# A change to a kernel

A Trainium2 kernel in raw Bass. Each change is traced through the code before it is run; then its result is given, and at the end why.

## The inputs

From the reference program:

~~~python
kernel_name = 'mk_conv_preact_d4_conv_nchw16_r4_758e38'
~~~

The reference program's inputs, by name, type and shape:

~~~text
x: float32 [8, 16, 128, 128]
L0_conv_weights: float32 [16, 16, 3, 3]
L0_conv_biases: float32 [16]
L2_conv_weight: float32 [16, 16, 3, 3]
L3_conv_K: float32 [3, 3, 16, 16]
~~~

## The kernel

This version passes the check below. Parts that the changes do not touch are left out, as marked.

~~~python
import concourse.bass as bass
import numpy as np
from concourse import mybir
from contextlib import ExitStack
B, C, H, W = 8, 16, 128, 128
G = 8
GC = C // G
EPS = 1e-5
TAPS = 3
WIN = 8
OUT_ROWS = WIN - TAPS + 1
NBLK = -(-H // OUT_ROWS)
LAST_ROW = H + 1 - WIN
OP = OUT_ROWS * C
FULL = (NBLK - 1) * OUT_ROWS
SPLIT_G = [(0, 4), (4, 4), (8, 4), (12, 4), (16, 4), (20, 2)]
NG = len(SPLIT_G)
WN = TAPS * OP
NMAT = 4
ROUNDS = C // (2 * NMAT)
NCHK = C // NMAT
STEPS = 5
K_IDENT = 0
K_SEL = K_IDENT + 128
K_RES = K_SEL + 128
K_TAP = K_RES + WN
K_HOT = K_TAP + TAPS * OUT_ROWS
K_EDGE = K_HOT + G
K_SHARE = K_EDGE + 4
K_ALL = K_SHARE + 4
def window_row(k):
    return OUT_ROWS * k - 1 if k < NBLK - 1 else LAST_ROW
# ... lines 33 to 35 left out
    row, ch = q // C, q % C
# ... lines 37 to 60 left out
    return c
def at(per, b, n=0):
    return b * per + n
def wait(eng, sem, value):
    if isinstance(value, int) and value <= 0:
        return
    eng.wait_ge(sem, value)
def build(nc, x, w0, b0, w2, w3, consts, y, rows_dram):
    f32, f32r = mybir.dt.float32, mybir.dt.float32r
    ALU, ACT, AX = mybir.AluOpType, mybir.ActivationFunctionType, mybir.AxisListType
    ctx = ExitStack()
    with ctx:
        def sb(name, shape, dt=f32):
            return ctx.enter_context(nc.sbuf_tensor(name, shape, dt))
        def pb(name, shape):
            return ctx.enter_context(nc.psum_tensor(name, shape, f32))
        def sem(name):
            return ctx.enter_context(nc.semaphore(name))
# ... lines 79 to 123 left out
            def __init__(self, name, own, host):
                self.name, self.base = name, own.base
                self.win, self.d, self.out, self.w, self.scaled = host.win, host.d, host.out, host.w, host.scaled
                self.col = sb(f"col_{name}", [128, 16])
                self.mv = sb(f"mv_{name}", [128, 2, 2])
                self.bn = sb(f"bn_{name}", [128, NBLK // 3 + 1, 6])
                self.s_stat, self.s_sum, self.s_ve, self.s_sd = own.s_stat, own.s_sum, own.s_ve, own.s_sd
                self.s_fix, self.s_w, self.s_dh, self.s_dl = own.s_fix, own.s_w, own.s_dh, own.s_dl
                self.s_acc, self.s_out, self.s_chain = own.s_acc, own.s_out, own.s_chain
        cA, cC = Conv("A", w0), Conv("C", w2)
        cD = Conv("D", w3, cA.d)
        cA1 = Lodger("A1", cA, cC)
        s_pad = sem("pad_C_ready")
# ... lines 137 to 139 left out
        DN = sb("DN", [H, C, W])
# ... lines 141 to 145 left out
        R = [[sb(f"R{s}{j}", [128, NMAT, 128]) for j in range(2)] for s in range(2)]
        V = [sb(f"V{ch}", [128, NMAT, 128]) for ch in range(NCHK)]
        U = [sb(f"U{ch}", [128, NMAT, 128]) for ch in range(NCHK)]
        sums = sb("sums", [128, 2, C])
        top = sb("top", [2 * C, 1])
        diag = sb("diag", [2 * C, 2 * C])
        norms = sb("norms", [128, C])
        scl = sb("scl", [128, 4, C])
        conv_ps = [pb(f"conv_ps{i}", [128, 4, W]) for i in range(2)]
        R_ps = [pb(f"R_ps{s}", [128, NMAT, 128]) for s in range(2)]
        V_ps = [pb(f"V_ps{s}", [128, NMAT, 128]) for s in range(2)]
        win_ps = pb("win_ps", [128, 512])
# ... lines 158 to 192 left out
        SP_X, POOL_X = (0, 1, 2, 5), (3, 4)
        SP_ROWS, POOL_ROWS = (0, 2, 3, 5), (1, 4)
        SP_Y, POOL_Y = (0, 2, 4, 5), (1, 3)
        def windows_of(groups):
            return sum(SPLIT_G[g][1] for g in groups)
# ... lines 198 to 203 left out
        def x1_moved(b):
            return at(16 * n_x1, b, -16 * n_x1_pool * (1 if isinstance(b, int) and b == 1 else 2))
        def load_x(eng, b, g):
# ... lines 207 to 209 left out
            if second:
                eng.wait_ge(s_zero, 2)
            else:
                wait(eng, cA.s_dl, at(NG, b - 1, g + 1))
            k0, kn = SPLIT_G[g]
            for k in range(k0, k0 + kn):
# ... lines 216 to 220 left out
        def rows_from_windows(eng, b, g, done=s_x1, first=0):
            if g == first:
                wait(eng, s_keep, at(1, b))
                wait(eng, s_U, at(NCHK, b - 1, 2))
            eng.wait_ge(cA.s_out, at(NG, b, g + 1))
            k0, kn = SPLIT_G[g]
            out = (cA1 if isinstance(b, int) and b == 1 else cA).out
            for k in range(k0, k0 + kn):
# ... lines 229 to 231 left out
                else:
                    first_row = FULL - (LAST_ROW + 1)
                    eng.dma_start(x1[FULL:H, :, :], out[first_row * C:OP, k, :]).then_inc(s_x1, 16)
        def store_x2(sp, b, ch):
            if ch == 0:
                wait(sp, cC.s_win, at(16 * n_x2, b))
            sp.wait_ge(s_x2, at(NCHK, b, ch + 1))
            cs = slice(NMAT * ch, NMAT * (ch + 1))
            sp.dma_start(rows_dram[1:H + 1, cs, :], x2[:, cs, :]).then_inc(s_xs, 16)
        def store_x2_edges(sp, b):
            sp.wait_ge(s_x2, at(NCHK, b, NCHK))
            sp.dma_start(rows_dram[0:1, :, :], x2[H - 1:H, :, :]).then_inc(s_xs, 16)
            sp.dma_start(rows_dram[H + 1:H + 2, :, :], x2[0:1, :, :]).then_inc(s_xs, 16)
        def load_x2(sp, b, g):
            if g == 0:
                wait(sp, cC.s_dl, at(NG, b))
                if isinstance(b, int) and b == 0:
                    sp.wait_ge(cA.s_dl, 2 * NG)
                sp.wait_ge(s_xs, at(16 * n_xs, b, 16 * n_xs))
            k0, kn = SPLIT_G[g]
            regular = min(kn, NBLK - 1 - k0)
            def windows(first_row, n):
                return bass.AP(tensor=rows_dram.tensor, offset=rows_dram.offset + first_row * C * W,
                               ap=[[W, WIN * C], [OUT_ROWS * C * W, n], [1, W]])
            sp.dma_start(cC.win[:, k0:k0 + regular, :], windows(OUT_ROWS * k0, regular)).then_inc(cC.s_win, 16)
            if regular < kn:
                sp.dma_start(cC.win[:, NBLK - 1:NBLK, :], windows(LAST_ROW + 1, 1)).then_inc(cC.s_win, 16)
        def windows_from_windows(sp, b):
            sp.wait_ge(cC.s_out, at(NG, b, NG))
            wait(sp, cD.s_dl, at(NG, b))
            o, w, last = cC.out, cD.win, NBLK - 1
            above = window_row(last) - OUT_ROWS * (last - 1)
            below = OUT_ROWS * last - (LAST_ROW + 1)
            sp.dma_start(w[C:C + OP, :, :], o[:, :, :]).then_inc(cD.s_win, 16)
            sp.dma_start(w[0:C, 1:last, :], o[OP - C:OP, 0:last - 1, :]).then_inc(cD.s_win, 16)
            sp.dma_start(w[0:C, last, :], o[above * C:(above + 1) * C, last - 1, :]).then_inc(cD.s_win, 16)
            sp.dma_start(w[(WIN - 1) * C:, 0:last - 1, :], o[0:C, 1:last, :]).then_inc(cD.s_win, 16)
            sp.dma_start(w[(WIN - 1) * C:, last - 1, :], o[below * C:(below + 1) * C, last, :])\
                .then_inc(cD.s_win, 16)
        TAIL = [(k0, k1, min(k1 // SPLIT_G[0][1] + 1, NG)) for k0, k1 in ((0, 9), (9, 18), (18, NBLK))]
        n_tail = [3, 3, 5]
        def windows_from_windows_last(sp):
            o, w, last = cC.out, cD.win, NBLK - 1
            wait(sp, cD.s_dl, at(NG, B - 1))
            for (k0, k1, groups), s in zip(TAIL, s_tail):
                sp.wait_ge(cC.s_out, at(NG, B - 1, groups))
                sp.dma_start(w[C:C + OP, k0:k1, :], o[:, k0:k1, :]).then_inc(s, 16)
                a0, a1 = max(k0, 1), min(k1, last)
                sp.dma_start(w[0:C, a0:a1, :], o[OP - C:OP, a0 - 1:a1 - 1, :]).then_inc(s, 16)
                b1 = min(k1, last - 1)
                sp.dma_start(w[(WIN - 1) * C:, k0:b1, :], o[0:C, k0 + 1:b1 + 1, :]).then_inc(s, 16)
            above = window_row(last) - OUT_ROWS * (last - 1)
            below = OUT_ROWS * last - (LAST_ROW + 1)
            sp.dma_start(w[0:C, last, :], o[above * C:(above + 1) * C, last - 1, :]).then_inc(s_tail[-1], 16)
            sp.dma_start(w[(WIN - 1) * C:, last - 1, :], o[below * C:(below + 1) * C, last, :])\
                .then_inc(s_tail[-1], 16)
        def store_y(sp, b, groups=range(NG), done=None):
            done = done or s_y
            def rows(lo, hi):
                return y[bass.ds(b, 1), :, lo:hi, :].rearrange("b c h w -> (b h) c w")
            wait(sp, s_ycol, at(1, b, 1))
            if 0 in groups:
                sp.dma_start(rows(H - 1, H), cC.out[OP - C:OP, NBLK - 1, :]).then_inc(s_yrow, 16)
            for g in groups:
                k0, kn = SPLIT_G[g]
                wait(sp, cD.s_out, at(NG, b, g + 1))
                for k in reversed(range(k0, k0 + kn)):
                    if k < NBLK - 1:
                        sp.dma_start(rows(OUT_ROWS * k, OUT_ROWS * (k + 1)), cD.out[:, k, :]).then_inc(done, 16)
                    else:
                        first = FULL - (LAST_ROW + 1)
                        sp.dma_start(rows(FULL, H - 1), cD.out[first * C:OP - C, k, :]).then_inc(done, 16)
        def newton(dve, link, inv, ve, sd, t1, t2):
            link(dve.reciprocal(t1, sd))
            link(dve.tensor_tensor(t2, t1, t1, ALU.mult))
            link(dve.tensor_tensor(t2, t2, ve, ALU.mult))
            link(dve.tensor_scalar(t2, t2, -0.5, 1.5, ALU.mult, ALU.add))
            link(dve.tensor_tensor(inv, t1, t2, ALU.mult))
        class Chain:
            def __init__(self, eng, s, per, b, done=0):
                self.eng, self.s, self.per, self.b, self.n = eng, s, per, b, done
            def __call__(self, ins):
                self.n += 1
                ins.then_inc(self.s, 1)
                self.eng.wait_ge(self.s, at(self.per, self.b, self.n))
        MEAN, NEG, VE, SD, T1, T2, INV, OUTB, DEV, ADD, SPARE, PART, SUM = 0, 1, 2, 3, 4, 5, 6, 7, 8, 10, 12, 13, 14
        def col(c, j, n=1, rows=128):
            return c.col[0:rows, j:j + n]
        NWIN_1, NWIN_2, NWIN_3 = 3, 8, 5
        NWIN = NWIN_1 + NWIN_2 + NWIN_3 + 2
        def is_tail(c, b):
            return c is cD and isinstance(b, int) and b == B - 1
        def shares(dve, link, c, b, main, last):
            rows, j = (OP, 2) if is_tail(c, b) else (128, 0)
            link(dve.tensor_tensor(col(c, PART, rows=rows), last, share[0:rows, j + 1:j + 2], ALU.mult))
            dve.scalar_tensor_tensor(col(c, SUM, rows=rows), main, share[0:rows, j:j + 1],
                                     col(c, PART, rows=rows), ALU.mult, ALU.add).then_inc(c.s_stat, 1)
        def win_stats_1(dve, c, b, *parts):
# ... lines 330 to 332 left out
            for part in parts:
# ... lines 334 to 339 left out
                    dve.wait_ge(c.s_win, at(16 * n, turn, 16 * n))
                for j in (range(3), range(3, 6), range(6, last))[part]:
                    if tail:
                        dve.wait_ge(cC.s_out, at(NG, b, (3 * j + 2) // SPLIT_G[0][1] + 1))
                    dve.bn_stats(c.bn[0:rows, j, :], src[:, 3 * j:3 * j + 3, :])
                if part == 2:
                    link = Chain(dve, c.s_chain, NWIN, b)
                    link(dve.bn_stats(c.bn[0:rows, last, :], src[:, NBLK - 1, :]))
                    dve.memset(col(c, SPARE), 0.0)
                    dve.bn_aggr(c.mv[0:rows, 0, :], c.bn[0:rows, 0:last, :])
# ... lines 350 to 380 left out
        def last_window(dve, c):
            return dve.tensor_scalar(c.win[:, NBLK - 1, :], c.win[:, NBLK - 1, :], edge_keep[:, 1:2],
                                     col(c, ADD + 1), ALU.mult, ALU.add)
        def win_stats_3(dve, c, b):
            link = Chain(dve, c.s_chain, NWIN, b, NWIN_1 + NWIN_2)
            dve.wait_ge(c.s_sum, at(2, b, 2))
            dve.tensor_scalar(col(c, VE), win_ps[:, 1:2], EPS, None, ALU.add).then_inc(c.s_ve, 1)
            dve.wait_ge(c.s_sd, at(1, b, 1))
            newton(dve, link, col(c, INV), col(c, VE), col(c, SD), col(c, T1), col(c, T2))
        def win_weights(dve, c, b):
            conv_weights(dve, Chain(dve, c.s_chain, NWIN, b, NWIN - 2), c, b, col(c, INV))
        def conv_weights(dve, link, c, b, inv):
            if c is not cA1:
                wait(dve, c.s_acc, at(NG, b))
            if c is cC and isinstance(b, int) and b == 0:
                dve.wait_ge(cA.s_acc, 2 * NG)
            link(dve.scalar_tensor_tensor(c.scaled[:, :], c.base[:, :], inv, residual, ALU.mult, ALU.add))
            link(dve.tensor_copy(c.w[:, 0, :], c.scaled[:, :]))
            dve.tensor_tensor(c.w[:, 1, :], c.scaled[:, :], c.w[:, 0, :].bitcast(f32), ALU.subtract)\
                .then_inc(c.s_w, 1)
        def low_parts(dve, c, b, g):
            k0, kn = SPLIT_G[g]
            dve.wait_ge(c.s_dh, at(NG, b, g + 1))
            dve.scalar_tensor_tensor(c.d[:, 1, k0:k0 + kn, 1:W + 1], c.win[:, k0:k0 + kn, :], col(c, MEAN),
                                     c.d[:, 0, k0:k0 + kn, 1:W + 1].bitcast(f32),
                                     ALU.subtract, ALU.subtract).then_inc(c.s_dl, 1)
        def high_parts(act, c, b, g):
            k0, kn = SPLIT_G[g]
            if c is cD:
                if isinstance(b, int) and b + 2 >= B:
                    act.wait_ge(cA.s_acc, at(NG, B))
                else:
                    act.wait_ge(cA.s_acc, at(NG, b + 2, g + 1))
            if is_tail(c, b) and g == 2:
                act.wait_ge(s_tail[1], 16 * n_tail[1])
            if is_tail(c, b) and g == 4:
                act.wait_ge(s_tail[2], 16 * n_tail[2])
            if is_tail(c, b) and g == 5:
                act.wait_ge(s_last, 1)
            if g == 0:
                act.wait_ge(c.s_fix, at(1, b, 1))
                if c is not cA1:
                    wait(act, c.s_acc, at(NG, b))
                if c is cC and isinstance(b, int) and b == 0:
                    act.wait_ge(cA.s_acc, 2 * NG)
                if c is cA:
                    wait(act, cD.s_acc, at(NG, b - 2))
                if c is cC:
                    act.wait_ge(c.s_win, at(16 * n_x2, b, 16 * n_x2))
            act.activation(c.d[:, 0, k0:k0 + kn, 1:W + 1], c.win[:, k0:k0 + kn, :], ACT.Identity,
                           bias=col(c, NEG)).then_inc(c.s_dh, 1)
        def win_mean(pe, c, b):
            rows = OP if is_tail(c, b) else 128
            pe.wait_ge(c.s_stat, at(2, b, 1))
            pe.matmul(win_ps[:, 0:1], same_group[0:rows, :], col(c, SUM, rows=rows), start=True, stop=True)\
                .then_inc(c.s_sum, 1)
        def win_var(pe, c, b):
            rows = OP if is_tail(c, b) else 128
            pe.wait_ge(c.s_stat, at(2, b, 2))
            pe.matmul(win_ps[:, 1:2], same_group[0:rows, :], col(c, SUM, rows=rows), start=True, stop=True)\
                .then_inc(c.s_sum, 1)
        NROW = 4 + 5
        def row_stats_1(dve, rows, s_bn, half):
            for g in range(half * G // 2, (half + 1) * G // 2):
                ins = dve.bn_stats(st[:, g, :], rows[:, GC * g:GC * (g + 1), :])
            if half == 1:
                ins.then_inc(s_bn, 1)
        def row_stats_2(dve, link, s_bn, s_sum, t, b):
            mean = t[:, 0, :]
            halves = st[:, :, :].rearrange("p g (a t) -> p (g a) t", t=3)
            dve.wait_ge(s_bn, at(2, b, 1))
            dve.wait_ge(s_sum, at(2, b, 1))
            link(dve.tensor_reduce(mean, row_ps[:, 0:2 * G].rearrange("p (g a) -> p g a", a=2), AX.X, ALU.add))
            d, sq = dev[:, 0, :], dev[:, 1, :]
            link(dve.tensor_tensor(d.rearrange("p (g a) -> p g a", a=2),
                                   halves[:, :, 1].rearrange("p (g a) -> p g a", a=2),
                                   mean.unsqueeze(2).broadcast_to([128, G, 2]), ALU.subtract))
            link(dve.scalar_tensor_tensor(sq, d, float(GC * W // 2), d, ALU.mult, ALU.mult))
            dve.tensor_tensor(sq, sq, halves[:, :, 2], ALU.add).then_inc(s_bn, 1)
        def row_stats_3(dve, link, s_sum, s_ve, t, b):
            dve.wait_ge(s_sum, at(2, b, 2))
            link(dve.tensor_reduce(t[:, 4, :], row_ps[:, 2 * G:4 * G].rearrange("p (g a) -> p g a", a=2),
                                   AX.X, ALU.add))
            dve.tensor_scalar(t[:, 2, :], t[:, 4, :], EPS, None, ALU.add).then_inc(s_ve, 1)
        def row_stats_4(dve, link, s_sd, t, b):
            dve.wait_ge(s_sd, at(1, b, 1))
            newton(dve, link, t[:, 1, :], t[:, 2, :], t[:, 3, :], t[:, 4, :], t[:, 5, :])
        def row_mean(pe, s_bn, s_sum, b):
            pe.wait_ge(s_bn, at(2, b, 1))
            pe.matmul(row_ps[:, 0:2 * G], ones_mean[:, :],
                      st[:, :, :].rearrange("p g (a t) -> p (g a) t", t=3)[:, :, 1],
                      start=True, stop=True).then_inc(s_sum, 1)
        def row_var(pe, s_bn, s_sum, b):
            pe.wait_ge(s_bn, at(2, b, 2))
            pe.matmul(row_ps[:, 2 * G:4 * G], ones_var[:, :], dev[:, 1, :], start=True, stop=True)\
                .then_inc(s_sum, 1)
        def conv_group(pe, c, b, g, prev, beside=False):
            k0, kn = SPLIT_G[g]
            if g == 0:
                pe.wait_ge(c.s_w, at(1, b, 1))
            pe.wait_ge(c.s_dl, at(NG, b, g + 1))
            if c is cC:
                pe.wait_ge(s_pad, at(NG, b, g + 1))
            if beside and g < 2:
                pe.wait_ge(s_V0, at(NCHK, b + 1, 2 + g + 1))
            elif g >= 2:
                pe.wait_ge(c.s_out, at(NG, b, g - 1))
            elif prev is not None:
                pe.wait_ge(prev[0].s_out, at(NG, prev[1], NG - 1 + g))
            n = 0
            for dx in range(TAPS):
                for wp, dp in ((0, 0), (0, 1), (1, 0)):
                    ins = pe.matmul(conv_ps[g % 2][0:OP, 0:kn, :], c.w[:, wp, dx * OP:(dx + 1) * OP],
                                    c.d[:, dp, k0:k0 + kn, dx:dx + W], start=n == 0, stop=n == 8)
                    n += 1
            ins.then_inc(c.s_acc, 1)
        def conv_out(act, c, b, g):
            k0, kn = SPLIT_G[g]
            act.wait_ge(c.s_acc, at(NG, b, g + 1))
            if g == 0:
                if c is cA and not (isinstance(b, int) and b == 0):
                    act.wait_ge(s_x1, x1_moved(b))
                if c is cC and isinstance(b, int) and b == 0:
                    act.wait_ge(s_x1, x1_moved(2))
                    act.wait_ge(s_x1_pool, 2 * 16 * n_x1_pool)
                if c is cC:
                    wait(act, cD.s_win, at(16 * n_x3, b))
                    wait(act, s_ycol, at(1, b))
                    wait(act, s_yrow, at(16, b))
                if c is cD:
                    wait(act, s_y, at(16 * n_y, b))
            wn = W - 1 if c is cD else W
            act.activation(c.out[:, k0:k0 + kn, 0:wn], conv_ps[g % 2][0:OP, 0:kn, 0:wn], ACT.Identity,
                           bias=col(c, OUTB, rows=OP)).then_inc(c.s_out, 1)
        def copy_column(pool, out, in_):
            p, *n = out.shape
            ones = ones_all[0:p, 0:int(np.prod(n))]
            if len(n) == 3:
                ones = ones.rearrange("p (a k o) -> p a k o", a=n[0], o=1)
            else:
                ones = ones.unsqueeze(2)
            return pool.tensor_tensor(out, in_, ones, ALU.mult)
        def y_column(pool, i):
            pool.wait_ge(cC.s_out, at(NG, i, NG))
            wait(pool, s_y, at(16 * n_y, i))
            copy_column(pool, cD.out[:, :, W - 1:W], cC.out[:, :, W - 1:W]).then_inc(s_ycol, 1)
        per_R = NCHK * (STEPS - 1)
        per_V = NCHK * (STEPS - 1)
        per_Vp = NCHK * STEPS
        T_ps = [V_ps[0], V_ps[1], conv_ps[0], conv_ps[1]]
        def n_R(r, k, s):
            return 2 * (STEPS - 1) * r + 2 * k + s + 1
        def n_Vp(r, k, s):
            return 2 * STEPS * r + 2 * k + s + 1
# ... lines 535 to 553 left out
        def pe_gram(pe, b, ch):
            s = ch % 2
            if ch >= 2:
                pe.wait_ge(s_R, at(per_R, b, n_R(0, STEPS - 2, s)))
            for m in range(NMAT):
                ins = pe.matmul(R_ps[s][:, m, :], DN[:, NMAT * ch + m, :], DN[:, NMAT * ch + m, :],
                                start=True, stop=True)
            ins.then_inc(s_Gr, 1)
        def pe_norms(pe, b, prev, nxt):
            wait(pe, s_x2, at(NCHK, b))
            for ch in range(NCHK):
                if ch == NCHK - 1:
                    pe_gram(pe, b, 0)
                pe.wait_ge(s_DN, at(NCHK, b, ch + 1))
                if ch >= 2:
                    if isinstance(b, int) and b < 2:
                        pe.wait_ge(cA.s_out, at(NG, 1, NG + ch - 3))
                    else:
                        pe.wait_ge(cD.s_out, at(NG, b - 2, NG + ch - 3))
                for m in range(NMAT):
                    ins = pe.transpose(T_ps[ch][:, m, :], DN[:, NMAT * ch + m, :], ident)
                ins.then_inc(s_T, 1)
            pe_gram(pe, b, 1)
            for g in range(NG):
                if nxt and prev and g == 1:
                    win_mean(pe, cA, b + 1)
                if prev:
                    conv_group(pe, cC, b - 1, g, None, True)
                if g == 2:
                    pe.wait_ge(s_abs, at(1, b, 1))
                    pe.transpose(row_ps[0:2 * C, 128:256], sums[:, :, :].rearrange("p a c -> p (a c)"), ident)\
                        .then_inc(s_nT, 1)
                if g == 3:
                    pe.wait_ge(s_dg, at(1, b, 1))
                    pe.matmul(row_ps[:, 256:256 + 2 * C], ones_all[0:2 * C, :], diag[:, :],
                              start=True, stop=True).then_inc(s_nB, 1)
        def pe_step(pe, b, r, k):
            for s in range(2):
                ch = 2 * r + s
                Rk = R[s][(k + r) % 2]
                if k == 0:
                    pe.wait_ge(s_R0, at(NCHK, b, ch + 1))
                    pe.wait_ge(s_V0, at(NCHK, b, ch + 1))
                    if r > 0:
                        pe.wait_ge(s_x2, at(NCHK, b, ch - 1))
                else:
                    pe.wait_ge(s_R, at(per_R, b, n_R(r, k - 1, s)))
                if k < STEPS - 1:
                    for m in range(NMAT):
                        ins = pe.matmul(R_ps[s][:, m, :], Rk[:, m, :], Rk[:, m, :], start=True, stop=True)
                    ins.then_inc(s_Rp, 1)
                elif r + 1 < ROUNDS:
                    pe_gram(pe, b, ch + 2)
                if k > 0:
                    pe.wait_ge(s_V, at(per_V, b, n_R(r, k - 1, s)))
                for m in range(NMAT):
                    ins = pe.matmul(V_ps[s][:, m, :], Rk[:, m, :], V[ch][:, m, :], start=True, stop=True)
                ins.then_inc(s_Vp, 1)
        def pe_cycle(pe, i, prev, nxt, nxt2):
            pe_norms(pe, i, prev, nxt)
            if nxt and prev:
                win_var(pe, cA, i + 1)
            for k in range(STEPS):
                pe_step(pe, i, 0, k)
            for g in range(NG):
                if prev and nxt:
                    conv_group(pe, cA, i + 1, g, (cC, i - 1))
                if prev and nxt and g == 2:
                    win_mean(pe, cD, i - 1)
                if prev and nxt and g == 4:
                    win_var(pe, cD, i - 1)
            for k in range(STEPS):
                pe_step(pe, i, 1, k)
# ... lines 627 to 631 left out
                    row_mean(pe, sB_bn, sB_sum, i + 1)
            if nxt:
                row_var(pe, sB_bn, sB_sum, i + 1)
            for g in range(NG):
                if prev:
                    conv_group(pe, cD, i - 1, g, (cA, i + 1) if nxt else (cC, i - 1))
                if g == 2:
                    row_mean(pe, sC_bn, sC_sum, i)
                if g == 3:
                    row_var(pe, sC_bn, sC_sum, i)
        def pe_end(pe):
            i = B - 1
            for g in range(NG):
                conv_group(pe, cC, i, g, (cD, i - 1))
            win_mean(pe, cD, i)
            win_var(pe, cD, i)
            for g in range(NG):
                conv_group(pe, cD, i, g, (cC, i))
        def act_sqrt(act, s_ve, s_sd, out, in_, b):
            act.wait_ge(s_ve, at(1, b, 1))
            act.activation(out, in_, ACT.Sqrt).then_inc(s_sd, 1)
        def act_norms(act, b, prev, nxt):
            for ch in range(NCHK):
                act.wait_ge(s_T, at(NCHK, b, ch + 1))
                act.activation(V[ch][:, :, :], T_ps[ch][:, :, :], ACT.Copy).then_inc(s_V0, 1)
            for g in range(NG):
                if prev and g < 2:
                    high_parts(act, cC, b - 1, 2 + 2 * g)
                    high_parts(act, cC, b - 1, 3 + 2 * g)
                if prev:
                    conv_out(act, cC, b - 1, g)
                if nxt and prev and g >= 3:
                    high_parts(act, cA, b + 1, g - 3)
        def act_step(act, b, r, k, s):
            act.wait_ge(s_Rp, at(per_R, b, n_R(r, k, s)))
            if k > 0:
                act.wait_ge(s_Vp, at(per_Vp, b, n_Vp(r, k - 1, s)))
            act.activation(R[s][(k + 1 + r) % 2][:, :, :], R_ps[s][:, :, :], ACT.Copy).then_inc(s_R, 1)
        def win_sqrt(act, c, b):
            act_sqrt(act, c.s_ve, c.s_sd, col(c, SD), col(c, VE), b)
        def keep_x1(act, b):
            wait(act, s_xs, at(16 * n_xs, b))
            c1 = NMAT * NCHK // 2
            act.activation(x2[:, c1:C, :], x1[:, c1:C, :], ACT.Copy).then_inc(s_keep, 1)
        def act_cycle(act, i, prev, nxt, nxt2):
# ... lines 677 to 685 left out
                    high_parts(act, cA, i + 1, 5)
                if k == 2:
                    keep_x1(act, i)
            for g in range(NG):
                if nxt and prev:
                    conv_out(act, cA, i + 1, g)
                if nxt and prev and g == 4:
                    win_sqrt(act, cD, i - 1)
            for k in range(STEPS - 1):
                act_step(act, i, 1, k, 0)
# ... lines 696 to 699 left out
                    if k >= 1:
                        high_parts(act, cD, i - 1, 2 * k - 2)
                        high_parts(act, cD, i - 1, 2 * k - 1)
            for g in range(NG):
                if prev:
                    conv_out(act, cD, i - 1, g)
                if nxt and g == 0:
                    act_sqrt(act, sB_ve, sB_sd, tB[:, 3, :], tB[:, 2, :], i + 1)
                if g == 3:
                    act_sqrt(act, sC_ve, sC_sd, tC[:, 3, :], tC[:, 2, :], i)
            high_parts(act, cC, i, 0)
            high_parts(act, cC, i, 1)
        def act_end(act):
            i = B - 1
            for g in range(2, NG):
                high_parts(act, cC, i, g)
            for g in range(NG):
                conv_out(act, cC, i, g)
            win_sqrt(act, cD, i)
            for g in range(NG):
                high_parts(act, cD, i, g)
            for g in range(NG):
                conv_out(act, cD, i, g)
        NROW_B = NROW + 1
        perB = NROW_B + 5
# ... lines 725 to 758 left out
        def dve_R0(dve, b, ch):
            s = ch % 2
            dve.wait_ge(s_Gr, at(NCHK, b, ch + 1))
            if ch >= 2:
                dve.wait_ge(s_Vp, at(per_Vp, b, n_Vp(0, STEPS - 2, s)))
            for m in range(NMAT):
                ins = dve.scalar_tensor_tensor(R[s][ch // 2][:, m, :], R_ps[s][:, m, :],
                                               scl[:, 1, NMAT * ch + m:NMAT * ch + m + 1], ident,
                                               ALU.mult, ALU.subtract)
            ins.then_inc(s_R0, 1)
# ... lines 769 to 789 left out
        def dve_rows_C_mean(dve, link, b):
            row_stats_2(dve, link, sC_bn, sC_sum, tC, b)
            link(dve.tensor_tensor(pick[:, 0, :], tC[:, 0, :], onehot, ALU.mult))
            link(dve.tensor_reduce(col(cC, MEAN), pick[:, 0, :], AX.X, ALU.add))
            dve.tensor_scalar(col(cC, NEG), col(cC, MEAN), -1.0, None, ALU.mult).then_inc(cC.s_fix, 1)
            link(dve.tensor_copy(col(cC, OUTB), col(cC, MEAN)))
        def dve_rows_C_weights(dve, link, b):
            row_stats_4(dve, link, sC_sd, tC, b)
            link(dve.tensor_tensor(pick[:, 1, :], tC[:, 1, :], onehot, ALU.mult))
            link(dve.tensor_reduce(col(cC, INV), pick[:, 1, :], AX.X, ALU.add))
            conv_weights(dve, link, cC, b, col(cC, INV))
            assert link.n == perRC, link.n
        def dve_rows_B_end(dve, link, b):
            row_stats_4(dve, link, sB_sd, tB, b)
            link(dve.tensor_tensor(tB[:, 4, :], tB[:, 2, :], tB[:, 1, :], ALU.mult))
            assert link.n == NROW_B, link.n
# ... lines 806 to 917 left out
        def pool_DN(pool, b):
            pool.wait_ge(sB_bn, at(2, b, 2))
            wait(pool, s_Gr, at(NCHK, b))
            for ch in range(NCHK):
                gs = slice(ch * NMAT // GC, (ch + 1) * NMAT // GC)
                pool.tensor_tensor(
                    DN[:, NMAT * ch:NMAT * (ch + 1), :].rearrange("p (g a) w -> p g (a w)", a=GC),
                    x1[:, NMAT * ch:NMAT * (ch + 1), :].rearrange("p (g a) w -> p g (a w)", a=GC),
                    tB[:, 0, gs].unsqueeze(2).broadcast_to([128, NMAT // GC, GC * W]),
                    ALU.subtract).then_inc(s_DN, 1)
        def pool_pads(pool, b, *groups):
            for g in groups:
                k0, kn = SPLIT_G[g]
                pool.wait_ge(cC.s_dl, at(NG, b, g + 1))
                d = cC.d[:, :, k0:k0 + kn, :]
                copy_column(pool, d[:, :, :, 0:1], d[:, :, :, W:W + 1].bitcast(f32))
                copy_column(pool, d[:, :, :, W + 1:W + 2], d[:, :, :, 1:2].bitcast(f32)).then_inc(s_pad, 1)
        def pool_add(pool, b, ch):
            pool.wait_ge(s_V, at(per_V, b, n_R(ch // 2, STEPS - 2, ch % 2)))
            if ch == 2:
                pool.wait_ge(s_keep, at(1, b, 1))
            kept = x1 if ch < 2 else x2
            pool.tensor_tensor(U[ch][:, :, :], V[ch][:, :, :], kept[:, NMAT * ch:NMAT * (ch + 1), :],
                               ALU.add).then_inc(s_U, 1)
# ... lines 942 to 964 left out
        def cycles(eng, cycle):
            cycle(eng, 0, False, True, True)
            cycle(eng, 1, True, True, True)
            with eng.Fori(2, B - 2) as i:
                cycle(eng, i, True, True, True)
            cycle(eng, B - 2, True, True, False)
            cycle(eng, B - 1, True, False, False)
        def load_taps(sp, c):
            sp.dma_start(c.compact[:, :, :, :].rearrange("p y x c -> p (y x c)"),
                         bass.AP(tensor=c.weights.tensor, offset=c.weights.offset,
                                 ap=[[0, WIN], [TAPS * TAPS * C, C], [1, TAPS * TAPS * C]]))\
                .then_inc(s_wld if c is cA else s_wrest, 16)
# ... lines 977 to 1022 left out
        def _(act):
            win_sqrt(act, cA, 0)
            for g in range(NG):
                high_parts(act, cA, 0, g)
            for g in range(NG):
                conv_out(act, cA, 0, g)
                if g == 3:
                    win_sqrt(act, cA1, 1)
                    high_parts(act, cA1, 1, 0)
                    high_parts(act, cA1, 1, 1)
                if g == 4:
                    high_parts(act, cA1, 1, 2)
            for g in range(3, NG):
                high_parts(act, cA1, 1, g)
            for g in range(NG):
                conv_out(act, cA1, 1, g)
                if g == 5:
                    act_sqrt(act, sB_ve, sB_sd, tB[:, 3, :], tB[:, 2, :], 0)
            cycles(act, act_cycle)
            act_end(act)
# ... lines 1043 to 1077 left out
        def _(pe):
            pe.wait_ge(s_cst, 16)
            pe.wait_ge(s_init, 3 + 2 * 2)
            win_mean(pe, cA, 0)
            win_var(pe, cA, 0)
            for g in range(NG):
                conv_group(pe, cA, 0, g, None)
                if g == 2:
                    win_mean(pe, cA1, 1)
                if g == 3:
                    win_var(pe, cA1, 1)
            for g in range(NG):
                conv_group(pe, cA1, 1, g, (cA, 0))
                if g == 3:
                    row_mean(pe, sB_bn, sB_sum, 0)
            row_var(pe, sB_bn, sB_sum, 0)
            cycles(pe, pe_cycle)
            pe_end(pe)
def kernel(x, L0_conv_weights, L0_conv_biases, L2_conv_weight, L3_conv_K):
    import concourse.bacc as bacc
    from concourse.bass_utils import run_bass_kernel_spmd
    def taps(w):
        return np.ascontiguousarray(w)
# ... lines 1101 to 1109 left out
    args = [nc.dram_tensor(n, a.shape, mybir.dt.from_np(a.dtype), kind="ExternalInput").ap()
            for n, a in arrays.items()]
    y = nc.dram_tensor("y", (B, C, H, W), mybir.dt.float32, kind="ExternalOutput").ap()
    rows_dram = nc.dram_tensor("rows_dram", (H + 2, C, W), mybir.dt.float32, kind="Internal").ap()
# ... lines 1114 to 1117 left out
~~~

## The check

Each version is built for the chip and then run in the instruction-level simulator with its race detector on. The run must end, and the outputs must be finite and agree with the reference within bounds. A version can fail by a data race, a semaphore race, a deadlock, NaN or inf, wrong values, a read of memory that it has not written, or a refusal by the build. The simulator fills memory that was never written with NaN and refuses most reads of bytes that still belong to an earlier tile. The race detector takes semaphore waits and drains, with what follows from them, as order. Queue order serves between TensorE's matmuls and transposes, except in the row-tile case below; on another engine it does not order a compute instruction's write after an earlier compute instruction's read, whatever the distance. It also counts as data races, when nothing orders them, two engines on one PSUM bank and 32-partition quadrant, reads included; two matmuls from different row tiles of one tiling mode into one bank and quadrant; and two Pool instructions in which different Q7 cores both read or both write the same 16 partitions, the cores being counted from each operand's start partition. A wait on an engine's compute instruction covers its earlier compute instructions. Most reads of SBUF or PSUM bytes last written under another tensor's name are refused, padding included.

## Change 1, to the kernel above

~~~diff
--- before.py
+++ after.py
@@ -15,6 +15,10 @@
 FULL = (NBLK - 1) * OUT_ROWS
 SPLIT_G = [(0, 4), (4, 4), (8, 4), (12, 4), (16, 4), (20, 2)]
 NG = len(SPLIT_G)
+CONV_ROWS = 3
+CONV_G = [(k, min(CONV_ROWS, NBLK - k)) for k in range(0, NBLK, CONV_ROWS)]
+CG = len(CONV_G)
+PITCH = W + 2
 WN = TAPS * OP
 NMAT = 4
 ROUNDS = C // (2 * NMAT)
@@ -61,6 +65,11 @@
     return c
 def at(per, b, n=0):
     return b * per + n
+def convs_of(g):
+    return -(-(SPLIT_G[g][0] + SPLIT_G[g][1]) // CONV_ROWS)
+def split_of(j):
+    last_row = CONV_G[j][0] + CONV_G[j][1] - 1
+    return last_row // SPLIT_G[0][1]
 def wait(eng, sem, value):
     if isinstance(value, int) and value <= 0:
         return
@@ -151,7 +160,7 @@
         diag = sb("diag", [2 * C, 2 * C])
         norms = sb("norms", [128, C])
         scl = sb("scl", [128, 4, C])
-        conv_ps = [pb(f"conv_ps{i}", [128, 4, W]) for i in range(2)]
+        conv_ps = [pb(f"conv_ps{i}", [128, 512]) for i in range(2)]
         R_ps = [pb(f"R_ps{s}", [128, NMAT, 128]) for s in range(2)]
         V_ps = [pb(f"V_ps{s}", [128, NMAT, 128]) for s in range(2)]
         win_ps = pb("win_ps", [128, 512])
@@ -222,7 +231,7 @@
             if g == first:
                 wait(eng, s_keep, at(1, b))
                 wait(eng, s_U, at(NCHK, b - 1, 2))
-            eng.wait_ge(cA.s_out, at(NG, b, g + 1))
+            eng.wait_ge(cA.s_out, at(CG, b, convs_of(g)))
             k0, kn = SPLIT_G[g]
             out = (cA1 if isinstance(b, int) and b == 1 else cA).out
             for k in range(k0, k0 + kn):
@@ -257,8 +266,8 @@
             if regular < kn:
                 sp.dma_start(cC.win[:, NBLK - 1:NBLK, :], windows(LAST_ROW + 1, 1)).then_inc(cC.s_win, 16)
         def windows_from_windows(sp, b):
-            sp.wait_ge(cC.s_out, at(NG, b, NG))
-            wait(sp, cD.s_dl, at(NG, b))
+            sp.wait_ge(cC.s_out, at(CG, b, CG))
+            wait(sp, cD.s_acc, at(CG, b))
             o, w, last = cC.out, cD.win, NBLK - 1
             above = window_row(last) - OUT_ROWS * (last - 1)
             below = OUT_ROWS * last - (LAST_ROW + 1)
@@ -268,13 +277,13 @@
             sp.dma_start(w[(WIN - 1) * C:, 0:last - 1, :], o[0:C, 1:last, :]).then_inc(cD.s_win, 16)
             sp.dma_start(w[(WIN - 1) * C:, last - 1, :], o[below * C:(below + 1) * C, last, :])\
                 .then_inc(cD.s_win, 16)
-        TAIL = [(k0, k1, min(k1 // SPLIT_G[0][1] + 1, NG)) for k0, k1 in ((0, 9), (9, 18), (18, NBLK))]
+        TAIL = [(k0, k1, min(k1 // CONV_ROWS + 1, CG)) for k0, k1 in ((0, 9), (9, 18), (18, NBLK))]
         n_tail = [3, 3, 5]
         def windows_from_windows_last(sp):
             o, w, last = cC.out, cD.win, NBLK - 1
             wait(sp, cD.s_dl, at(NG, B - 1))
             for (k0, k1, groups), s in zip(TAIL, s_tail):
-                sp.wait_ge(cC.s_out, at(NG, B - 1, groups))
+                sp.wait_ge(cC.s_out, at(CG, B - 1, groups))
                 sp.dma_start(w[C:C + OP, k0:k1, :], o[:, k0:k1, :]).then_inc(s, 16)
                 a0, a1 = max(k0, 1), min(k1, last)
                 sp.dma_start(w[0:C, a0:a1, :], o[OP - C:OP, a0 - 1:a1 - 1, :]).then_inc(s, 16)
@@ -294,7 +303,7 @@
                 sp.dma_start(rows(H - 1, H), cC.out[OP - C:OP, NBLK - 1, :]).then_inc(s_yrow, 16)
             for g in groups:
                 k0, kn = SPLIT_G[g]
-                wait(sp, cD.s_out, at(NG, b, g + 1))
+                wait(sp, cD.s_out, at(CG, b, convs_of(g)))
                 for k in reversed(range(k0, k0 + kn)):
                     if k < NBLK - 1:
                         sp.dma_start(rows(OUT_ROWS * k, OUT_ROWS * (k + 1)), cD.out[:, k, :]).then_inc(done, 16)
@@ -340,7 +349,7 @@
                     dve.wait_ge(c.s_win, at(16 * n, turn, 16 * n))
                 for j in (range(3), range(3, 6), range(6, last))[part]:
                     if tail:
-                        dve.wait_ge(cC.s_out, at(NG, b, (3 * j + 2) // SPLIT_G[0][1] + 1))
+                        dve.wait_ge(cC.s_out, at(CG, b, j + 1))
                     dve.bn_stats(c.bn[0:rows, j, :], src[:, 3 * j:3 * j + 3, :])
                 if part == 2:
                     link = Chain(dve, c.s_chain, NWIN, b)
@@ -391,9 +400,9 @@
             conv_weights(dve, Chain(dve, c.s_chain, NWIN, b, NWIN - 2), c, b, col(c, INV))
         def conv_weights(dve, link, c, b, inv):
             if c is not cA1:
-                wait(dve, c.s_acc, at(NG, b))
+                wait(dve, c.s_acc, at(CG, b))
             if c is cC and isinstance(b, int) and b == 0:
-                dve.wait_ge(cA.s_acc, 2 * NG)
+                dve.wait_ge(cA.s_acc, 2 * CG)
             link(dve.scalar_tensor_tensor(c.scaled[:, :], c.base[:, :], inv, residual, ALU.mult, ALU.add))
             link(dve.tensor_copy(c.w[:, 0, :], c.scaled[:, :]))
             dve.tensor_tensor(c.w[:, 1, :], c.scaled[:, :], c.w[:, 0, :].bitcast(f32), ALU.subtract)\
@@ -408,9 +417,9 @@
             k0, kn = SPLIT_G[g]
             if c is cD:
                 if isinstance(b, int) and b + 2 >= B:
-                    act.wait_ge(cA.s_acc, at(NG, B))
+                    act.wait_ge(cA.s_acc, at(CG, B))
                 else:
-                    act.wait_ge(cA.s_acc, at(NG, b + 2, g + 1))
+                    act.wait_ge(cA.s_acc, at(CG, b + 2, convs_of(g)))
             if is_tail(c, b) and g == 2:
                 act.wait_ge(s_tail[1], 16 * n_tail[1])
             if is_tail(c, b) and g == 4:
@@ -420,11 +429,11 @@
             if g == 0:
                 act.wait_ge(c.s_fix, at(1, b, 1))
                 if c is not cA1:
-                    wait(act, c.s_acc, at(NG, b))
+                    wait(act, c.s_acc, at(CG, b))
                 if c is cC and isinstance(b, int) and b == 0:
-                    act.wait_ge(cA.s_acc, 2 * NG)
+                    act.wait_ge(cA.s_acc, 2 * CG)
                 if c is cA:
-                    wait(act, cD.s_acc, at(NG, b - 2))
+                    wait(act, cD.s_acc, at(CG, b - 2))
                 if c is cC:
                     act.wait_ge(c.s_win, at(16 * n_x2, b, 16 * n_x2))
             act.activation(c.d[:, 0, k0:k0 + kn, 1:W + 1], c.win[:, k0:k0 + kn, :], ACT.Identity,
@@ -475,28 +484,29 @@
             pe.matmul(row_ps[:, 2 * G:4 * G], ones_var[:, :], dev[:, 1, :], start=True, stop=True)\
                 .then_inc(s_sum, 1)
         def conv_group(pe, c, b, g, prev, beside=False):
-            k0, kn = SPLIT_G[g]
+            k0, kn = CONV_G[g]
             if g == 0:
                 pe.wait_ge(c.s_w, at(1, b, 1))
-            pe.wait_ge(c.s_dl, at(NG, b, g + 1))
+            pe.wait_ge(c.s_dl, at(NG, b, split_of(g) + 1))
             if c is cC:
-                pe.wait_ge(s_pad, at(NG, b, g + 1))
+                pe.wait_ge(s_pad, at(NG, b, split_of(g) + 1))
             if beside and g < 2:
                 pe.wait_ge(s_V0, at(NCHK, b + 1, 2 + g + 1))
             elif g >= 2:
-                pe.wait_ge(c.s_out, at(NG, b, g - 1))
+                pe.wait_ge(c.s_out, at(CG, b, g - 1))
             elif prev is not None:
-                pe.wait_ge(prev[0].s_out, at(NG, prev[1], NG - 1 + g))
-            n = 0
+                pe.wait_ge(prev[0].s_out, at(CG, prev[1], CG - 1 + g))
+            n, cols = 0, (kn - 1) * PITCH + W
             for dx in range(TAPS):
                 for wp, dp in ((0, 0), (0, 1), (1, 0)):
-                    ins = pe.matmul(conv_ps[g % 2][0:OP, 0:kn, :], c.w[:, wp, dx * OP:(dx + 1) * OP],
-                                    c.d[:, dp, k0:k0 + kn, dx:dx + W], start=n == 0, stop=n == 8)
+                    run = c.d[:, dp, :, :].rearrange("p k w -> p (k w)")
+                    ins = pe.matmul(conv_ps[g % 2][0:OP, 0:cols], c.w[:, wp, dx * OP:(dx + 1) * OP],
+                                    run[:, k0 * PITCH + dx:k0 * PITCH + dx + cols], start=n == 0, stop=n == 8)
                     n += 1
             ins.then_inc(c.s_acc, 1)
         def conv_out(act, c, b, g):
-            k0, kn = SPLIT_G[g]
-            act.wait_ge(c.s_acc, at(NG, b, g + 1))
+            k0, kn = CONV_G[g]
+            act.wait_ge(c.s_acc, at(CG, b, g + 1))
             if g == 0:
                 if c is cA and not (isinstance(b, int) and b == 0):
                     act.wait_ge(s_x1, x1_moved(b))
@@ -510,7 +520,8 @@
                 if c is cD:
                     wait(act, s_y, at(16 * n_y, b))
             wn = W - 1 if c is cD else W
-            act.activation(c.out[:, k0:k0 + kn, 0:wn], conv_ps[g % 2][0:OP, 0:kn, 0:wn], ACT.Identity,
+            got = conv_ps[g % 2][0:OP, 0:kn * PITCH].rearrange("p (k w) -> p k w", w=PITCH)
+            act.activation(c.out[:, k0:k0 + kn, 0:wn], got[:, :, 0:wn], ACT.Identity,
                            bias=col(c, OUTB, rows=OP)).then_inc(c.s_out, 1)
         def copy_column(pool, out, in_):
             p, *n = out.shape
@@ -521,13 +532,13 @@
                 ones = ones.unsqueeze(2)
             return pool.tensor_tensor(out, in_, ones, ALU.mult)
         def y_column(pool, i):
-            pool.wait_ge(cC.s_out, at(NG, i, NG))
+            pool.wait_ge(cC.s_out, at(CG, i, CG))
             wait(pool, s_y, at(16 * n_y, i))
             copy_column(pool, cD.out[:, :, W - 1:W], cC.out[:, :, W - 1:W]).then_inc(s_ycol, 1)
         per_R = NCHK * (STEPS - 1)
         per_V = NCHK * (STEPS - 1)
         per_Vp = NCHK * STEPS
-        T_ps = [V_ps[0], V_ps[1], conv_ps[0], conv_ps[1]]
+        T_ps = [V_ps[0], V_ps[1]] + [conv_ps[j][:, :].rearrange("p (m w) -> p m w", m=NMAT) for j in range(2)]
         def n_R(r, k, s):
             return 2 * (STEPS - 1) * r + 2 * k + s + 1
         def n_Vp(r, k, s):
@@ -567,23 +578,23 @@
                 pe.wait_ge(s_DN, at(NCHK, b, ch + 1))
                 if ch >= 2:
                     if isinstance(b, int) and b < 2:
-                        pe.wait_ge(cA.s_out, at(NG, 1, NG + ch - 3))
+                        pe.wait_ge(cA.s_out, at(CG, 1, CG + ch - 3))
                     else:
-                        pe.wait_ge(cD.s_out, at(NG, b - 2, NG + ch - 3))
+                        pe.wait_ge(cD.s_out, at(CG, b - 2, CG + ch - 3))
                 for m in range(NMAT):
                     ins = pe.transpose(T_ps[ch][:, m, :], DN[:, NMAT * ch + m, :], ident)
                 ins.then_inc(s_T, 1)
             pe_gram(pe, b, 1)
-            for g in range(NG):
+            for g in range(CG):
                 if nxt and prev and g == 1:
                     win_mean(pe, cA, b + 1)
                 if prev:
                     conv_group(pe, cC, b - 1, g, None, True)
-                if g == 2:
+                if g == 3:
                     pe.wait_ge(s_abs, at(1, b, 1))
                     pe.transpose(row_ps[0:2 * C, 128:256], sums[:, :, :].rearrange("p a c -> p (a c)"), ident)\
                         .then_inc(s_nT, 1)
-                if g == 3:
+                if g == 5:
                     pe.wait_ge(s_dg, at(1, b, 1))
                     pe.matmul(row_ps[:, 256:256 + 2 * C], ones_all[0:2 * C, :], diag[:, :],
                               start=True, stop=True).then_inc(s_nB, 1)
@@ -615,12 +626,12 @@
                 win_var(pe, cA, i + 1)
             for k in range(STEPS):
                 pe_step(pe, i, 0, k)
-            for g in range(NG):
+            for g in range(CG):
                 if prev and nxt:
                     conv_group(pe, cA, i + 1, g, (cC, i - 1))
-                if prev and nxt and g == 2:
+                if prev and nxt and g == 3:
                     win_mean(pe, cD, i - 1)
-                if prev and nxt and g == 4:
+                if prev and nxt and g == 6:
                     win_var(pe, cD, i - 1)
             for k in range(STEPS):
                 pe_step(pe, i, 1, k)
@@ -632,20 +643,20 @@
                     row_mean(pe, sB_bn, sB_sum, i + 1)
             if nxt:
                 row_var(pe, sB_bn, sB_sum, i + 1)
-            for g in range(NG):
+            for g in range(CG):
                 if prev:
                     conv_group(pe, cD, i - 1, g, (cA, i + 1) if nxt else (cC, i - 1))
-                if g == 2:
+                if g == 3:
                     row_mean(pe, sC_bn, sC_sum, i)
-                if g == 3:
+                if g == 5:
                     row_var(pe, sC_bn, sC_sum, i)
         def pe_end(pe):
             i = B - 1
-            for g in range(NG):
+            for g in range(CG):
                 conv_group(pe, cC, i, g, (cD, i - 1))
             win_mean(pe, cD, i)
             win_var(pe, cD, i)
-            for g in range(NG):
+            for g in range(CG):
                 conv_group(pe, cD, i, g, (cC, i))
         def act_sqrt(act, s_ve, s_sd, out, in_, b):
             act.wait_ge(s_ve, at(1, b, 1))
@@ -654,14 +665,14 @@
             for ch in range(NCHK):
                 act.wait_ge(s_T, at(NCHK, b, ch + 1))
                 act.activation(V[ch][:, :, :], T_ps[ch][:, :, :], ACT.Copy).then_inc(s_V0, 1)
-            for g in range(NG):
+            for g in range(CG):
                 if prev and g < 2:
                     high_parts(act, cC, b - 1, 2 + 2 * g)
                     high_parts(act, cC, b - 1, 3 + 2 * g)
                 if prev:
                     conv_out(act, cC, b - 1, g)
-                if nxt and prev and g >= 3:
-                    high_parts(act, cA, b + 1, g - 3)
+                if nxt and prev and g in (4, 5, 7):
+                    high_parts(act, cA, b + 1, (4, 5, 7).index(g))
         def act_step(act, b, r, k, s):
             act.wait_ge(s_Rp, at(per_R, b, n_R(r, k, s)))
             if k > 0:
@@ -686,10 +697,10 @@
                     high_parts(act, cA, i + 1, 5)
                 if k == 2:
                     keep_x1(act, i)
-            for g in range(NG):
+            for g in range(CG):
                 if nxt and prev:
                     conv_out(act, cA, i + 1, g)
-                if nxt and prev and g == 4:
+                if nxt and prev and g == 6:
                     win_sqrt(act, cD, i - 1)
             for k in range(STEPS - 1):
                 act_step(act, i, 1, k, 0)
@@ -700,12 +711,12 @@
                     if k >= 1:
                         high_parts(act, cD, i - 1, 2 * k - 2)
                         high_parts(act, cD, i - 1, 2 * k - 1)
-            for g in range(NG):
+            for g in range(CG):
                 if prev:
                     conv_out(act, cD, i - 1, g)
                 if nxt and g == 0:
                     act_sqrt(act, sB_ve, sB_sd, tB[:, 3, :], tB[:, 2, :], i + 1)
-                if g == 3:
+                if g == 5:
                     act_sqrt(act, sC_ve, sC_sd, tC[:, 3, :], tC[:, 2, :], i)
             high_parts(act, cC, i, 0)
             high_parts(act, cC, i, 1)
@@ -713,12 +724,12 @@
             i = B - 1
             for g in range(2, NG):
                 high_parts(act, cC, i, g)
-            for g in range(NG):
+            for g in range(CG):
                 conv_out(act, cC, i, g)
             win_sqrt(act, cD, i)
             for g in range(NG):
                 high_parts(act, cD, i, g)
-            for g in range(NG):
+            for g in range(CG):
                 conv_out(act, cD, i, g)
         NROW_B = NROW + 1
         perB = NROW_B + 5
@@ -1024,19 +1035,19 @@
             win_sqrt(act, cA, 0)
             for g in range(NG):
                 high_parts(act, cA, 0, g)
-            for g in range(NG):
+            for g in range(CG):
                 conv_out(act, cA, 0, g)
-                if g == 3:
+                if g == 5:
                     win_sqrt(act, cA1, 1)
                     high_parts(act, cA1, 1, 0)
                     high_parts(act, cA1, 1, 1)
-                if g == 4:
+                if g == 6:
                     high_parts(act, cA1, 1, 2)
             for g in range(3, NG):
                 high_parts(act, cA1, 1, g)
-            for g in range(NG):
+            for g in range(CG):
                 conv_out(act, cA1, 1, g)
-                if g == 5:
+                if g == 7:
                     act_sqrt(act, sB_ve, sB_sd, tB[:, 3, :], tB[:, 2, :], 0)
             cycles(act, act_cycle)
             act_end(act)
@@ -1080,15 +1091,15 @@
             pe.wait_ge(s_init, 3 + 2 * 2)
             win_mean(pe, cA, 0)
             win_var(pe, cA, 0)
-            for g in range(NG):
+            for g in range(CG):
                 conv_group(pe, cA, 0, g, None)
-                if g == 2:
+                if g == 3:
                     win_mean(pe, cA1, 1)
-                if g == 3:
+                if g == 5:
                     win_var(pe, cA1, 1)
-            for g in range(NG):
+            for g in range(CG):
                 conv_group(pe, cA1, 1, g, (cA, 0))
-                if g == 3:
+                if g == 5:
                     row_mean(pe, sB_bn, sB_sum, 0)
             row_var(pe, sB_bn, sB_sum, 0)
             cycles(pe, pe_cycle)
~~~

### Trace

1. Inventory, in diff order.
 - Constants: CONV_G, CG, PITCH; helpers convs_of and split_of.
 - conv_ps becomes [128, 512] fp32, still one 2 KiB bank each.
 - rows_from_windows: the cA.s_out wait is counted in CG.
 - windows_from_windows: cC.s_out in CG; the cD.s_dl wait becomes cD.s_acc.
 - TAIL and windows_from_windows_last: group counts in CONV_ROWS.
 - store_y: cD.s_out through convs_of.
 - win_stats_1: the tail wait on cC.s_out becomes j + 1.
 - conv_weights and high_parts: s_acc thresholds.
 - conv_group and conv_out: three windows per group, a flat moving operand, 390-column views of PSUM.
 - y_column, T_ps and pe_norms: thresholds and a view.
 - PE and ACT loops over CG, with inserted small matmuls, square roots and high parts moved.

2. Numbers. NBLK = 22, so CONV_G is (0,3), (3,3), ..., (18,3), (21,1) and CG = 8. split_of gives 0,1,2,2,3,4,5,5. The last rows are 2,5,8,11,14,17,20,21, which lie in those splits of four. convs_of gives 2,3,4,6,7,8 for splits ending at rows 3,7,11,15,19,21; the conv groups so counted end at rows 5,8,11,17,20,21. Both maps cover their rows.

3. Does the flat operand leave its bytes? For three rows, cols = 2*130 + 128 = 388, below 512. At the last group, dx = 2 ends at 21*130 + 2 + 128 = 2860 = 22*130, the end of the plane. For group 0, dx = 2 ends at 390, the end of row 2. The additional columns are pads and neighbours inside the same rows. Each row's columns 0 and 129 were already read by dx = 0 and dx = 2, and for cC the `s_pad` wait carries split_of(g) + 1. No unwritten byte is added.

4. Does conv_out read PSUM columns that no matmul wrote? The view spans kn*130 = 390, but `got[:, :, 0:wn]` stops at 260 + 127 = 387, the last column written. For the one-row group it stops at 127. The first of nine matmuls has start, covering the same 388 columns. The Trainium skill's PSUM page limits one matmul output to a single bank of 512 fp32; 388 fits.

5. Bank reuse. Group g >= 2 waits for s_out 8b + g - 1, which is conv_out of g - 2, the last user of the same parity. With prev, g = 0 waits for 8*prev + 7, group 6 in bank 0; g = 1 waits for 8*prev + 8, group 7 in bank 1. CG is even, so parity holds across images. In pe_norms, ch = 2 waits for 8(b-2) + 7 and ch = 3 for 8(b-2) + 8, the same pair of banks. `beside` waits for s_V0 of chunks 2 and 3, the ACT copies out of those banks. The view T_ps splits 512 columns into four of 128, matching the old layout.

6. Reuse of d. cD high_parts for split g waits for cA.s_acc 8(b+2) + convs_of(g). For g = 0 that is two groups, rows 0 to 5, covering rows 0 to 3; group 2 starts at row 6. For g = 3 it is six groups, through row 17, covering row 15. In the reverse direction cA waits for all eight groups of cD image b - 2. Both directions close.

7. The s_dl to s_acc exchange in windows_from_windows. At image b the wait is 8b, all convs of cD image b - 1. Each of those waited for s_dl, so the reads of cD.win by ACT and DVE are covered transitively. Could it hang? PE runs cD image b - 1 at the end of a cycle, before cC image b in the next, and the preceding wait on `cC.s_out` already needs the latter. It cannot add a cycle.

8. Issue order on ACT and PE. ACT issues cC high parts 2 and 3 before conv_out 0, and 4 and 5 before conv_out 1; PE needs split 2 first at group 2. The cA high parts at g = 4, 5, 7 need only s_fix and earlier s_acc, and win_mean for cA is issued at g = 1. The DVE order inside dve_norms and dve_step is left out, so it is not judged.

9. TAIL. The chunks give 9//3 + 1 = 4, 18//3 + 1 = 7 and min(8, 8) = 8 groups. The first chunk's third copy reads o rows 1 to 9; four groups cover row 11. The second reads up to row 18; seven groups cover row 20. Closed.

10. win_stats_1 on the tail. `dve.wait_ge(cC.s_out, at(CG, b, j + 1))` precedes bn_stats of rows 3j to 3j + 2. j = 0 needs group 0, threshold 8b + 1; j = 3 needs rows 9 to 11, threshold 8b + 4; j = 6 needs rows 18 to 20, threshold 8b + 7. Each of these is exact. The loop ends at last - 1 = 6, since NBLK // 3 = 7.

11. What follows the loop in part 2? `link(dve.bn_stats(c.bn[0:rows, last, :], src[:, NBLK - 1, :]))` reads row 21. Which group writes it? Group 7, (21, 1), whose conv_out raises cC.s_out to 8b + 8. The last DVE wait was 8b + 7. Formerly, j = 6 gave (3*6 + 2)//4 + 1 = 6 = NG, whose group held rows 20 and 21, so that wait also covered this read. Does anything else close it? The Chain constructor issues no wait, and its own wait comes after the instruction. The assignment of src is left out, but the tail waits on cC.s_out, and win_mean with OP rows on the tail, show that src is cC.out there. The left-out lines stand before the j loop; only an unseen earlier wait for all eight groups would help, and it would make the printed per-j waits pointless.

12. Is the opposing write concurrent? In act_end, conv_out(cC, 7, 7) writes cC.out[:, 21, 0:128] on ACT, and DVE reads those bytes with no wait on its increment. s_out 63 is met by group 6, so nothing orders the pair.

13. Weighing. Build legality, PSUM extents, bank parity, d reuse and the DMA waits all close. The tail read of row 21 on DVE against the ACT write of group 7 is unordered on every schedule, and it occurs in the last image. Stale values there would also disturb the last image's mean, but the race detector would meet the pair first. The forecast is a data race on cC.out.

Verdict before the run: it fails with a data race (chance of passing: 7 in 100).

### Result

The version failed with a data race.

~~~text
RaceCondition: Single-core race (core 0)
WRITE(out_C) without proper synchronization with prior op READ(out_C) which is DVE instruction #1550, but this WRITE is only synchronized with DVE instructions through #1542.
Prior Instruction I-4117 : DVE BNStats out=[dt.float32@bn_D_set+42:[[48, 96], [1, 6]]] in=[dt.float32@out_C_set+2688:[[2816, 96], [1, 128]]]  update:S[chain_D]++1
Current Instruction I-2007 : ACT Activation wait:S[acc_C_ready]>=64 out=[dt.float32@out_C_set+2688:[[2816, 96], [1, 128]]] in=[dt.float32@conv_ps1_set:[[512, 96], [1, 128]], dt.float32@col_C_set+7:[[16, 96], [1, 1]], 1, 0] func=ActivationFunctionType.Identity  update:S[out_C_ready]++1
~~~

## Trying a fix

Step 11 found this fault. The prior line's DVE BNStats #1550 reads out_C+2688, which is row 21 (21*128). The current line's ACT write waits only for acc_C 64, group 7 of image 7. The read needs cC.s_out 64, while j = 6 supplies 63.

~~~diff
--- before.py
+++ after.py
@@ -354,4 +354,6 @@
                 if part == 2:
                     link = Chain(dve, c.s_chain, NWIN, b)
+                    if tail:
+                        dve.wait_ge(cC.s_out, at(CG, b, CG))
                     link(dve.bn_stats(c.bn[0:rows, last, :], src[:, NBLK - 1, :]))
                     dve.memset(col(c, SPARE), 0.0)
~~~

At b = 7 the new wait is for 64, which the row 21 write itself raises, so the read follows it. The chain count is untouched. The kernel before the change also waited for all groups at this point, so the wait should close no cycle. What remains is the tail of cD, behind the reported write, where a fault could still be hidden; the printed thresholds there agree. Chance of passing: 89 in 100.

The patched version passed the check.

The pass confirms that ordering the row 21 read after its write cures the fault, although the patched version was not run on a chip. The wait orders no more than that read needs. It could equally stand just before `link = Chain(dve, c.s_chain, NWIN, b)`. The patch takes `tail` from left-out lines, likely `is_tail(c, b)`.

## Why change 1 failed

The rule is the checker's: between engines, order comes from semaphore waits and drains, with what follows from them, and a count does not cover a later group that has yet to raise it. Before the change, j = 6 gave (18 + 2)//4 + 1 = 6 = NG, so the loop's last wait also covered row 21. The Trainium skill's architecture page calls unsynchronised access to the same memory a real hazard, so a chip could take statistics from stale row 21 (not run).

The trace in hindsight. The forecast was right, and steps 11 and 12 decided it. One statement in step 6 is false: `wait(act, cD.s_acc, at(CG, b - 2))` is 8(b - 2), which covers cD only through image b - 3, not b - 2. Image b - 3 is the last cD user of the shared `d` before cA image b, since cycle i runs cA i + 1 ahead of cD i - 1, so the step's conclusion that the reuse closes still stands.

The failing run settles the doubt about `src` and the left-out lines of `win_stats_1`: the read was of `out_C`, and no unseen wait covered it. Step 8 left the DVE order unjudged because its lines are left out; the patched version's pass shows no fault there in the simulator. No second fault showed.

To carry over. When a regrouping changes which rows one semaphore count covers, recheck reads placed after a loop that relied on its final wait: a remainder row may now belong to a later group.
